# A change to a kernel

A Trainium2 kernel in raw Bass for eight cores. Each change is traced through the code before it is run; then its result is given, and at the end why.

## The inputs

From the reference program:

~~~python
kernel_name = 'mk_recurrent_d1_jaxref_r8_1c3831'
~~~

The reference program's inputs, by name, type and shape, before any split over the cores:

~~~text
L0_attn_x: float32 [32, 256, 128]
L0_attn_rel_pos: float32 [16, 256]
L0_attn_in_proj_w: float32 [384, 128]
L0_attn_in_proj_b: float32 [384]
L0_attn_out_w: float32 [128, 128]
L0_attn_out_b: float32 [128]
L0_attn_w1: float32 [512, 128]
L0_attn_b1: float32 [512]
L0_attn_w2: float32 [128, 512]
L0_attn_b2: float32 [128]
L0_attn_ln1_g: float32 [128]
L0_attn_ln1_b: float32 [128]
L0_attn_ln2_g: float32 [128]
L0_attn_ln2_b: float32 [128]
L0_ffn_W_r: float32 [128, 128]
L0_ffn_W_k: float32 [128, 128]
L0_ffn_W_v: float32 [128, 128]
L0_ffn_mu_r: float32 [128]
L0_ffn_mu_k: float32 [128]
~~~

## The kernel

This version passes the check below. Parts that the changes do not touch are left out, as marked.

~~~python
from contextlib import ExitStack
import numpy as np
import concourse.bass as bass
from concourse import mybir
CORES = 8
ALL_BATCHES, SEQ, EMB, HEADS = 32, 256, 128, 16
BATCHES = ALL_BATCHES // CORES
PAIRS = BATCHES // 2
LAST, LATE = BATCHES - 1, BATCHES - 2
HEAD_DIM = EMB // HEADS
TILE = 128
TT = SEQ // TILE
HIDDEN = 4 * EMB
FT = HIDDEN // TILE
EPS = 1e-5
BOTH_SCALE, BOTH_OFFSET = 1 + EPS, EPS * EPS
MASKED = -1e30
QSCALE = HEAD_DIM ** -0.5
HALF = HEADS // 2
GROUP = 4
ROWS = 32
GROUPS = HEADS // GROUP
ALL_GROUPS = BATCHES * GROUPS
SCORES = TILE + SEQ
UNITS = 3
SQUARE = 32
TURN_LAG = 1
VALUE_LAG = 2
CHAIN = 5
THIRD_BY_VECTOR = (1, 4, 8, 11, 12)
HELD = 4
WARM_PRODUCTS = 11
HOLD_PRODUCTS = 4
C_ID = 0
C_WQ = C_ID + EMB
C_WK_ATT = C_WQ + EMB
C_BQ = C_WK_ATT + EMB
C_BK = C_BQ + 1
# ... lines 39 to 42 left out
C_MR = C_L2 + 1
C_MK = C_MR + 1
C_BV = C_MK + 1
C_B1 = C_BV + 1
C_MASK = C_B1 + FT
C_MIX = C_MASK + GROUPS
C_WV_ATT = C_MIX
C_WR = C_WV_ATT + EMB
C_WK = C_WR + EMB
C_WV = C_WK + EMB
C_MLP = C_WV + EMB
C_WO = C_MLP
C_W1 = C_WO + EMB
C_W2 = C_W1 + HIDDEN
C_BO = C_W2 + HIDDEN
C_B2 = C_BO + EMB
C_ALL = C_B2 + EMB
F32 = mybir.dt.float32
BF16 = mybir.dt.bfloat16
ALU = mybir.AluOpType
ACT = mybir.ActivationFunctionType
def group_heads(grp):
    return [grp // 2 * HALF + 2 * j + grp % 2 for j in range(GROUP)]
def first_step(b):
    return (b + 1) * GROUPS - 1 + VALUE_LAG
def gated_block(nc, x, consts, rel_qk, out):
    with ExitStack() as ctx:
        def sb(name, shape, dt=F32):
            return ctx.enter_context(nc.sbuf_tensor(name, shape, dt))
        def sem(name):
            return ctx.enter_context(nc.semaphore(name))
# ... lines 74 to 86 left out
        xn0 = sb("xn0", [128, BATCHES, TT, EMB])
        xh = sb("xh", [128, 2, TT, EMB])
        xn0T = sb("xn0T", [128, BATCHES, SEQ + 1])
        xn1T = sb("xn1T", [128, BATCHES, SEQ])
        vst = sb("vst", [128, BATCHES, TT, HEADS, 32])
# ... lines 92 to 122 left out
        bank = {name: ctx.enter_context(nc.psum_tensor(name, [128, 512], F32))
                for name in ("psS0", "psS1", "psS2", "psS3", "psB0", "psB1", "psP", "psQ")}
        s_x = [sem(f"s_xin{b}") for b in range(BATCHES)]
        s_cqk, s_cmix, s_cmlp = sem("s_cqk"), sem("s_cmix"), sem("s_cmlp")
        s_relA = [sem(f"s_relA{grp}") for grp in range(GROUPS)]
        s_bq, s_fill, s_vfill, s_idle = sem("s_bq"), sem("s_fill"), sem("s_vfill"), sem("s_idle")
        s_stats, s_mv, s_lna, s_rstd = sem("s_stats"), sem("s_mv"), sem("s_lna"), sem("s_rstd")
        s_negmean, s_xh = sem("s_negmean"), sem("s_xh")
        s_xn0 = [sem(f"s_xnorm{b}") for b in range(BATCHES)]
        s_xhps, s_xn0ps, s_xn1T, s_xn0T = sem("s_xhps"), sem("s_xn0ps"), sem("s_xn1T"), sem("s_xn0T")
        s_qps, s_kaps, s_q = sem("s_qps"), sem("s_kaps"), sem("s_q")
        s_kT, s_first, s_km = sem("s_kT"), sem("s_first"), sem("s_km")
# ... lines 135 to 144 left out
        s_xb, s_x1, s_st2, s_mv2 = sem("s_xb"), sem("s_x1"), sem("s_st2"), sem("s_mv2")
        s_var2, s_ln2, s_mean2 = sem("s_var2"), sem("s_ln2"), sem("s_mean2")
        s_xh2, s_x1b = sem("s_xh2"), sem("s_x1b")
        s_x2Tps, s_xmT, s_upps = sem("s_x2Tps"), sem("s_xmT"), sem("s_upps")
        s_h, s_hv = sem("s_h"), sem("s_hv")
        s_dnps, s_gy, s_gated, s_base = sem("s_dnps"), sem("s_gy"), sem("s_gated"), sem("s_base")
        s_halves = sem("s_halves")
        s_yo = [sem(f"s_yo{b}") for b in range(BATCHES)]
        s_out = [sem(f"s_out{b}") for b in range(BATCHES)]
        def col(c):
            return cst[:, c:c + 1]
        def spread(c):
            return cst[:, c:c + EMB].unsqueeze(1).to_broadcast([128, TT, EMB])
        def thirds(g):
            by_vector = sum(done <= g for done in THIRD_BY_VECTOR)
            return (s_again2, by_vector) if g in THIRD_BY_VECTOR else (s_less2, g + 1 - by_vector)
        def fourths(g):
            return (s_last3, 1) if g == ALL_GROUPS - 1 else (s_less3, g + 1)
        def chains(s):
            return [(b, s - first_step(b)) for b in range(BATCHES) if -2 <= s - first_step(b) <= CHAIN]
        XH_BANK = ["psB0", "psQ", "psP", "psP"]
        XN0_BANK = ["psP", "psQ", "psP", "psP"]
        QK_BANK = [None, "psQ", "psB1", "psB1"]
        V_BANK = ["psP", "psP"]
        MIX_K_BANK = ["psP", "psP"]
        MIX_R_BANK = ["psQ", "psB1"]
        MIX_Y_BANK = ["psQ", "psB1"]
        BIAS_BANK = "psQ"
        ATTEND_BANK = ["psP", "psQ", "psP", "psS0"]
        MIDDLE_BANK = ["psP", "psP", "psP"]
        UP_BANK = [("psP", "psQ"), ("psP", "psQ"), ("psS1", "psS2")]
        DOWN_BANK = ["psP", "psP", "psP"]
        LAST_MIDDLE_BANK = ["psS3", "psB1"]
        LAST_UP_BANK = [("psS0", "psS1"), ("psS2", "psB0")]
        LAST_DOWN_BANK = ["psQ", "psS3"]
        def q_source(b):
            return bank["psQ" if b == 0 else QK_BANK[b]][:, 0:SEQ]
        def k_source(b):
            return bank["psB1"][:, 0:SEQ] if b == 0 else bank[QK_BANK[b]][:, SEQ:2 * SEQ]
        block = ctx.enter_context(nc.Block())
        @block.sync
        def _(sp):
            xv = x.rearrange("b (t p) e -> b p t e", p=TILE)
            ov = out.rearrange("b (t p) e -> b p t e", p=TILE)
            def load_x(b):
                sp.dma_start(xin[:, b], xv[b]).then_inc(s_x[b], 16)
            def load_rel(grp):
                rows = slice(grp * GROUP, (grp + 1) * GROUP)
                sp.dma_start(relA[:, rows], rel_qk[:, rows]).then_inc(s_relA[grp], 16)
            def store_out(b):
                sp.wait_ge(s_yo[b], 1)
                sp.dma_start(ov[b], yo[:, b % 2]).then_inc(s_out[b], 16)
            def store_half(b, t):
                sp.wait_ge(s_halves, t + 1)
                sp.dma_start(ov[b, :, t], yo[:, b % 2, t]).then_inc(s_out[b], 16)
            load_x(0)
            sp.dma_start(cst[:, 0:C_MIX], consts[:, 0:C_MIX]).then_inc(s_cqk, 16)
            load_x(1)
            load_rel(0)
            load_x(2)
            load_x(3)
            sp.dma_start(cst[:, C_MIX:C_MLP], consts[:, C_MIX:C_MLP]).then_inc(s_cmix, 16)
            for grp in range(1, GROUPS):
                load_rel(grp)
            sp.dma_start(cst[:, C_MLP:C_ALL], consts[:, C_MLP:C_ALL]).then_inc(s_cmlp, 16)
            for b in range(LAST):
                store_out(b)
            for t in range(TT):
                store_half(LAST, t)
            for b in range(BATCHES):
                sp.wait_ge(s_out[b], 16 * TT if b == LAST else 16)
        @block.gpsimd
        def _(pool):
            def power(b0, b1, n):
                pool.wait_ge(s_lna, n)
                nc.gpsimd.tensor_tensor(rstd[:, :, b0:b1], lna[:, :, b0:b1], neghalf[:, :, b0:b1],
                                        ALU.pow).then_inc(s_rstd, 1)
            def norm0(b):
                pool.wait_ge(s_rstd, min(b + 2, 4))
                pool.wait_ge(s_negmean, min(b + 1, 3))
                for t in range(TT):
                    ins = nc.gpsimd.tensor_scalar(xn0[:, b, t], xin[:, b, t], negmean[:, b, t:t + 1],
                                                  rstd[:, 0, b, t:t + 1], ALU.add, ALU.mult)
                ins.then_inc(s_xn0[b], 1)
            def keys_apart(b):
                first = 0 if b else 1
                pool.wait_ge(s_kT, b + 1)
                shape = [128, GROUPS - first, SEQ]
                nc.gpsimd.tensor_tensor(kM[:, b, first:GROUPS], kT[:, b].unsqueeze(1).to_broadcast(shape),
                                        cst[:, C_MASK + first:C_MASK + GROUPS].unsqueeze(2).to_broadcast(shape),
                                        ALU.mult).then_inc(s_km, 1)
            def differences(p):
                pool.wait_ge(s_xn0T, 2 * p + 2)
                if p:
                    pool.wait_ge(s_xk, p)
                    pool.wait_ge(s_xr, p)
                both = slice(2 * p, 2 * p + 2)
                nc.gpsimd.tensor_tensor(dx[:], xn0T[:, both, 1:SEQ + 1], xn0T[:, both, 0:SEQ],
                                        ALU.subtract).then_inc(s_dx, 1)
            def square(p):
                pool.wait_ge(s_krelu, p + 1)
                nc.gpsimd.tensor_tensor(krelu[:], krelu[:], krelu[:], ALU.mult).then_inc(s_kact, 1)
            def less_max(g, j0, j1, done):
                pool.wait_ge(s_max, GROUP * g + j1)
                for t, keys in enumerate((slice(0, TILE), slice(TILE, SCORES))):
                    rows = score[:, g % 2, j0:j1, keys]
                    top = negmax[:, GROUP * g + j0:GROUP * g + j1, t].unsqueeze(2).to_broadcast(list(rows.shape))
                    ins = nc.gpsimd.tensor_tensor(rows, top, rows, ALU.subtract)
                ins.then_inc(done, 1)
            def residual(b):
                pool.wait_ge(s_bo, 1)
                pool.wait_ge(s_xn0[b], 1)
                if b:
                    pool.wait_ge(s_x1, TT * b)
                bias = bo[:].unsqueeze(1).to_broadcast([128, TT, EMB])
                nc.gpsimd.tensor_tensor(xb[:], xn0[:, b], bias, ALU.add).then_inc(s_xb, 1)
            def power2(b):
                pool.wait_ge(s_var2, b + 1)
                nc.gpsimd.tensor_tensor(lnb[:, 1], lnb[:, 0], neghalf[:, 0, 0], ALU.pow).then_inc(s_ln2, 1)
            def norm2(b):
                nc.gpsimd.tensor_scalar(lnb[:, 2], mv2[:, :, 0], -1.0, 1.0, ALU.mult, ALU.mult).then_inc(s_mean2, 1)
                pool.wait_ge(s_ln2, b + 1)
                pool.wait_ge(s_mean2, b + 1)
                if b:
                    pool.wait_ge(s_x2Tps, b)
                for t in range(TT):
                    ins = nc.gpsimd.tensor_scalar(xh2[:, t], x1[:, b % 2, t], lnb[:, 2, t:t + 1],
                                                  lnb[:, 1, t:t + 1], ALU.add, ALU.mult)
                ins.then_inc(s_xh2, 1)
            def without_down(b):
                pool.wait_ge(s_cmlp, 16)
                pool.wait_ge(s_x1, TT * (b + 1))
                nc.gpsimd.tensor_tensor(x1b[:], x1[:, b % 2], spread(C_B2), ALU.add).then_inc(s_x1b, 1)
                pool.wait_ge(s_x1b, b + 1)
                pool.wait_ge(s_gate, b // 2 + 1)
                nc.gpsimd.tensor_tensor(gated[:], x1b[:], gate[:, b].rearrange("p (t e) -> p t e", t=TT),
                                        ALU.mult).then_inc(s_gated, 1)
                pool.wait_ge(s_gated, b + 1)
                nc.gpsimd.tensor_tensor(base[:, b % 2], gated[:], xin[:, b], ALU.add).then_inc(s_base, 1)
            def finish(b):
                pool.wait_ge(s_gy, b + 1)
                pool.wait_ge(s_base, b + 1)
                if b >= 2:
                    pool.wait_ge(s_out[b - 2], 16)
                nc.gpsimd.tensor_tensor(yo[:, b % 2], gy[:], base[:, b % 2], ALU.add).then_inc(s_yo[b], 1)
            nc.gpsimd.memset(neghalf[:], -0.5).then_inc(s_fill, 1)
            nc.gpsimd.memset(xn0T[:, :, 0:1], 0.0).then_inc(s_fill, 1)
            nc.gpsimd.memset(vst[:, 1:BATCHES], 0.0).then_inc(s_fill, 1)
            pool.wait_ge(s_fill, 3)
            pool.wait_ge(s_vfill, 1)
            for i in (1, 0):
                pool.wait_ge(s_lna, 1)
                nc.gpsimd.tensor_tensor(rstd[:, i, 0], lna[:, i, 0], neghalf[:, i, 0], ALU.pow).then_inc(s_rstd, 1)
            for gg in range(2):
                column = vst[:].rearrange("p s t (m g) w -> p (s t m) g w", g=2)[:, :, gg, 16 + 8 * gg:17 + 8 * gg]
                nc.gpsimd.memset(column, 1.0).then_inc(s_fill, 1)
            power(1, 2, 2)
            norm0(1)
            pool.wait_ge(s_cqk, 16)
            keys_apart(0)
            for s in range(ALL_GROUPS):
                if s in (6, 10):
                    keys_apart(s // GROUPS + 1)
                if s in (7, 11):
                    power2(s // GROUPS - 1)
                    norm2(s // GROUPS - 1)
                if s < ALL_GROUPS - 1:
                    less_max(s, 0, 2, s_less01)
                else:
                    less_max(s, 0, 1, s_less01)
                    less_max(s, 3, 4, s_last3)
                if s == 0:
                    power(2, BATCHES, 3)
                if s == 1:
                    norm0(2)
                    norm0(3)
                if s == 2:
                    differences(0)
                    keys_apart(1)
                if s == 5:
                    square(0)
                if s == 7:
                    differences(1)
                if s == 8:
                    without_down(0)
                if s == 11:
                    square(1)
                if s == 12:
                    without_down(1)
                    finish(0)
                if s == 14:
                    finish(1)
                if s in (5, 9, 13):
                    residual(s // GROUPS - 1)
            power2(LATE)
            norm2(LATE)
            residual(LAST)
            without_down(LATE)
            power2(LAST)
            pool.wait_ge(s_xh2, LAST + TT)
            without_down(LAST)
            finish(LATE)
        @block.scalar
        def _(act):
            def turned(b):
                act.wait_ge(s_xhps, b + 1)
                if b:
                    act.wait_ge(s_xn0ps, b + 1)
                nc.scalar.activation(xn1T[:, b], bank[XH_BANK[b]][:, 0:SEQ], ACT.Identity, scale=col(C_G1),
                                     bias=col(C_L1)).then_inc(s_xn1T, 1)
            def turned0(b):
                act.wait_ge(s_fill, 2)
                act.wait_ge(s_xn0ps, b + 1)
                nc.scalar.activation(xn0T[:, b, 1:SEQ + 1], bank[XN0_BANK[b]][:, SEQ:2 * SEQ],
                                     ACT.Copy).then_inc(s_xn0T, 1)
            def queries(b):
                act.wait_ge(s_qps, b + 1)
                if b:
                    act.wait_ge(s_kaps, b + 1)
                nc.scalar.activation(qT[:, b], q_source(b), ACT.Identity, scale=QSCALE, bias=bqs[:]).then_inc(s_q, 1)
            def keys(b):
                nc.scalar.activation(kT[:, b], k_source(b), ACT.Identity, bias=col(C_BK)).then_inc(s_kT, 1)
            def values(p):
                act.wait_ge(s_vps, p + 1)
                dst = vst[:, 2 * p:2 * p + 2].rearrange("p s t h w -> p (s t h w)")
                dst = bass.AP(dst.tensor, dst.offset,
                              [list(dst.ap[0]), [64, 2 * TT * HEADS // 2], [32 + HEAD_DIM, 2], [1, HEAD_DIM]])
                nc.scalar.activation(dst, bank[V_BANK[p]][:].rearrange("p (m g w) -> p m g w", g=2, w=HEAD_DIM),
                                     ACT.Copy).then_inc(s_v, 1)
            def relu_k(p):
                act.wait_ge(s_kps, p + 1)
                if p:
                    act.wait_ge(s_yps, p)
                nc.scalar.activation(krelu[:], bank[MIX_K_BANK[p]][:], ACT.Relu, scale=0.5).then_inc(s_krelu, 1)
            def tanh_r(p):
                act.wait_ge(s_rps, p + 1)
                nc.scalar.activation(thr[:, p], bank[MIX_R_BANK[p]][:], ACT.Tanh, scale=0.5).then_inc(s_thr, 1)
            def tanh_y(p):
                act.wait_ge(s_y2, p + 1)
                if p:
                    act.wait_ge(s_gate, p)
                nc.scalar.activation(thy[:], thr[:, p], ACT.Tanh).then_inc(s_thy, 1)
            def less_max(g, j, done):
                n = GROUP * g + j
                act.wait_ge(s_max, n + 1)
                for t, keys in enumerate((slice(0, TILE), slice(TILE, SCORES))):
                    rows = score[:, g % 2, j, keys]
                    ins = nc.scalar.activation(rows, rows, ACT.Identity, scale=-1.0, bias=negmax[:, n, t:t + 1])
                ins.then_inc(done, 1)
            def exponentiate(g, i):
                act.wait_ge(s_turned, UNITS * g + i + 1)
                if g >= HELD:
                    act.wait_ge(s_pv, g // 2 - 1)
                nc.scalar.activation(prob[:, g % HELD, i], bank[f"psB{i % 2}"][:], ACT.Exp).then_inc(s_prob, 1)
            def take_middle(b):
                act.wait_ge(s_x2Tps, b + 1)
                if b:
                    act.wait_ge(s_upps, 2 * b)
                nc.scalar.activation(xmT[:], bank[MIDDLE_BANK[b]][:, 0:SEQ], ACT.Identity, scale=col(C_G2),
                                     bias=col(C_L2)).then_inc(s_xmT, 1)
            def hidden(b, i):
                act.wait_ge(s_upps, 2 * b + i + 1)
                if b:
                    act.wait_ge(s_dnps, b)
                ps = bank[UP_BANK[b][i]]
                for j in range(2):
                    k = 2 * i + j
                    ins = nc.scalar.activation(hT[:, k], ps[:, j * SEQ:(j + 1) * SEQ], ACT.Relu, bias=col(C_B1 + k))
                ins.then_inc(s_h, 1)
            act.wait_ge(s_fill, 1)
            nc.scalar.activation(warm[:], neghalf[:, 0, 0, 0:1], ACT.Exp)
            act.wait_ge(s_cqk, 16)
            turned(0)
            act.wait_ge(s_bq, 1)
            queries(0)
            act.wait_ge(s_kaps, 1)
            act.wait_ge(s_first, 1)
            keys(0)
            for s in range(ALL_GROUPS):
                g = s - TURN_LAG
                if s == 0:
                    turned0(0)
                    turned(1)
                    turned0(1)
                if s == 4:
                    turned(3)
                    turned0(3)
                if s == 5:
                    tanh_r(0)
                if s == 6:
                    queries(2)
                    keys(2)
                if s == 8:
                    take_middle(0)
                if s == 9:
                    hidden(0, 1)
                if s == 10:
                    queries(3)
                    keys(3)
                if s == 12:
                    tanh_r(1)
                    take_middle(1)
                if s == 13:
                    hidden(1, 1)
                if g >= 0:
                    exponentiate(g, 0)
                    if s == 10:
                        relu_k(1)
                    exponentiate(g, 1)
# ... lines 454 to 458 left out
                if s == 14:
                    tanh_y(1)
                if s == ALL_GROUPS - 1:
                    less_max(s, 1, s_last1)
                if s not in THIRD_BY_VECTOR:
                    less_max(s, 2, s_less2)
                if s == 1:
                    act.wait_ge(s_fill, 5)
                    values(0)
                if s == 4:
                    relu_k(0)
                if s == 8:
                    hidden(0, 0)
                if s == 12:
                    hidden(1, 0)
                if g >= 0 and s % 2 == 0:
                    exponentiate(g, 2)
                if s < ALL_GROUPS - 1:
                    less_max(s, 3, s_less3)
                if s % 2 == 1:
                    exponentiate(g, 2)
                if s == 2:
                    turned(2)
                    turned0(2)
                if s == 5:
                    values(1)
            for i in range(UNITS):
                exponentiate(ALL_GROUPS - 1, i)
            take_middle(LATE)
            hidden(LATE, 0)
            hidden(LATE, 1)
            act.wait_ge(s_upps, 2 * LAST)
            for t in range(TT):
                act.wait_ge(s_x2Tps, LAST + t + 1)
                nc.scalar.activation(xmT[:, t * TILE:(t + 1) * TILE], bank[LAST_MIDDLE_BANK[t]][:, 0:TILE], ACT.Identity,
                                     scale=col(C_G2), bias=col(C_L2)).then_inc(s_xmT, 1)
            act.wait_ge(s_dnps, LAST)
            for t in range(TT):
                act.wait_ge(s_upps, 2 * LAST + 2 * t + 1)
                for k in range(2):
                    ins = nc.scalar.activation(hT[:, k, t * TILE:(t + 1) * TILE],
                                               bank[LAST_UP_BANK[t][0]][:, k * TILE:(k + 1) * TILE], ACT.Relu,
                                               bias=col(C_B1 + k))
                ins.then_inc(s_h, 1)
        @block.vector
        def _(dve):
            def token_stats(b):
                dve.wait_ge(s_x[b], 16)
                for t in range(TT):
                    ins = nc.vector.bn_stats(stats[:, b, t], xin[:, b, t])
                ins.then_inc(s_stats, 1)
            def token_means(b):
                dve.wait_ge(s_stats, b + 1)
                for t in range(TT):
                    ins = nc.vector.bn_aggr(mv[:, b, t], stats[:, b, t])
                ins.then_inc(s_mv, 1)
            def norm_args(b0, b1):
                dve.wait_ge(s_mv, b1)
                v = mv[:, b0:b1, :, 1]
                nc.vector.tensor_scalar(lna[:, 1, b0:b1], v, BOTH_SCALE, BOTH_OFFSET, ALU.mult, ALU.add)
                nc.vector.tensor_scalar(lna[:, 0, b0:b1], v, EPS, None, ALU.add).then_inc(s_lna, 1)
                nc.vector.tensor_scalar(negmean[:, b0:b1], mv[:, b0:b1, :, 0], -1.0, None,
                                        ALU.mult).then_inc(s_negmean, 1)
            def norm1(b):
                if b >= 2:
                    dve.wait_ge(s_xhps, b - 1)
                for t in range(TT):
                    ins = nc.vector.tensor_scalar(xh[:, b % 2, t], xin[:, b, t], mv[:, b, t, 0:1],
                                                  rstd[:, 1, b, t:t + 1], ALU.subtract, ALU.mult)
                ins.then_inc(s_xh, 1)
            def first_keys(g0, g1):
                dve.wait_ge(s_kaps, 1)
                shape = [128, g1 - g0, SEQ]
                nc.vector.scalar_tensor_tensor(out=kM[:, 0, g0:g1], in0=k_source(0).unsqueeze(1).to_broadcast(shape),
                                               scalar=col(C_BK),
                                               in1=cst[:, C_MASK + g0:C_MASK + g1].unsqueeze(2).to_broadcast(shape),
                                               op0=ALU.add, op1=ALU.mult).then_inc(s_first, 1)
            def mix(p, dst, c, done, used):
                both = slice(2 * p, 2 * p + 2)
                dve.wait_ge(s_dx, p + 1)
                if p:
                    dve.wait_ge(used, p)
                nc.vector.scalar_tensor_tensor(out=dst[:], in0=dx[:], scalar=col(c), in1=xn0T[:, both, 0:SEQ],
                                               op0=ALU.mult, op1=ALU.add).then_inc(done, 1)
            def product(p):
                dve.wait_ge(s_yps, p + 1)
                dve.wait_ge(s_thr, p + 1)
                nc.vector.scalar_tensor_tensor(out=thr[:, p], in0=thr[:, p], scalar=1.0, in1=bank[MIX_Y_BANK[p]][:],
                                               op0=ALU.add, op1=ALU.mult).then_inc(s_y2, 1)
            def gates(p):
                dve.wait_ge(s_thy, p + 1)
                nc.vector.scalar_tensor_tensor(out=gate[:, 2 * p:2 * p + 2].rearrange("p b n -> p (b n)"), in0=thy[:],
                                               scalar=1.0, in1=thr[:, p], op0=ALU.add, op1=ALU.mult).then_inc(s_gate, 1)
# ... lines 552 to 564 left out
            def less_max(g, j, done):
                n = GROUP * g + j
                dve.wait_ge(s_max, n + 1)
                for t, keys in enumerate((slice(0, TILE), slice(TILE, SCORES))):
                    ins = nc.vector.scalar_tensor_tensor(
                        out=score[:, g % 2, j, keys], in0=bank[f"psS{j}"][:, keys], scalar=negmax[:, n, t:t + 1],
                        in1=relA[:, n % HEADS, SEQ - (t + 1) * TILE:SEQ], op0=ALU.add, op1=ALU.add)
                ins.then_inc(done, 1)
            def turn_heads(b, u):
                dve.wait_ge(s_pv, 2 * b + u + 1)
                nc.vector.transpose(heads[:, u].rearrange("p n i g w -> p (n i g w)"),
                                    bank["psQ"][:, 0:SEQ]).then_inc(s_heads, 1)
            def normalise(b, u):
                dve.wait_ge(s_heads, 2 * b + u + 1)
                nc.vector.reciprocal(rsum[:, u], heads[:, u, :, 1, :, 0]).then_inc(s_rsum, 1)
                dve.wait_ge(s_rsum, 2 * b + u + 1)
                nc.vector.tensor_tensor(
                    on[:, :, u], heads[:, u, :, 0],
                    rsum[:, u].unsqueeze(3).to_broadcast([128, SEQ // SQUARE, 2, HEAD_DIM]), ALU.mult).then_inc(s_on, 1)
            def turn_back(b):
                dve.wait_ge(s_on, 2 * b + 2)
                if b:
                    dve.wait_ge(s_attps, b)
                nc.vector.transpose(onT[:], on[:].rearrange("p n u g w -> p (n u g w)")).then_inc(s_onT, 1)
            def add_biases():
                dve.wait_ge(s_bvps, 1)
                nc.vector.tensor_tensor(bo[:], bank[BIAS_BANK][:, 0:EMB], cst[:, C_BO:C_BO + EMB],
                                        ALU.add).then_inc(s_bo, 1)
            def middle_stats(b):
# ... lines 594 to 597 left out
                for t in range(TT):
                    nc.vector.tensor_tensor(x1[:, b % 2, t], bank[ATTEND_BANK[b]][:, t * EMB:(t + 1) * EMB],
                                            xb[:, t], ALU.add).then_inc(s_x1, 1)
                for t in range(TT):
# ... lines 602 to 611 left out
            def last_norm2():
                dve.wait_ge(s_ln2, BATCHES)
                dve.wait_ge(s_x2Tps, LAST)
                for t in range(TT):
                    nc.vector.tensor_scalar(xh2[:, t], x1[:, LAST % 2, t], mv2[:, t, 0:1], lnb[:, 1, t:t + 1],
                                            ALU.subtract, ALU.mult).then_inc(s_xh2, 1)
            def gate_down(b):
                dve.wait_ge(s_dnps, b + 1)
                dve.wait_ge(s_gate, b // 2 + 1)
                if b:
                    dve.wait_ge(s_yo[b - 1], 1)
                ps = bank[DOWN_BANK[b]]
                nc.vector.tensor_tensor(gy[:], ps[:, 0:SEQ].rearrange("p (t e) -> p t e", t=TT),
                                        gate[:, b].rearrange("p (t e) -> p t e", t=TT), ALU.mult).then_inc(s_gy, 1)
# ... lines 626 to 630 left out
            dve.wait_ge(s_rstd, 1)
            norm1(0)
            dve.wait_ge(s_cqk, 16)
            nc.vector.tensor_scalar(bqs[:], col(C_BQ), QSCALE, None, ALU.mult).then_inc(s_bq, 1)
# ... lines 635 to 638 left out
            for t in range(TT):
                ins = nc.vector.tensor_scalar(xn0[:, 0, t], xin[:, 0, t], mv[:, 0, t, 0:1], rstd[:, 0, 0, t:t + 1],
                                              ALU.subtract, ALU.mult)
            ins.then_inc(s_xn0[0], 1)
            first_keys(0, 1)
            dve.wait_ge(s_rstd, 3)
            norm1(1)
            for s in range(ALL_GROUPS):
                for j in range(GROUP):
                    row_max(s * GROUP + j)
                if s in THIRD_BY_VECTOR:
                    less_max(s, 2, s_again2)
                if s == ALL_GROUPS - 1:
                    middle_stats(LATE)
                for b, at in chains(s):
                    if at == -2:
                        turn_heads(b, 0)
                        normalise(b, 0)
                    if at == 0:
                        turn_heads(b, 1)
                        normalise(b, 1)
                        turn_back(b)
                    if at == 1 and b < LATE:
                        middle_stats(b)
                if s == 10:
                    gate_down(0)
                if s == 13:
                    gate_down(1)
                if s == 0:
                    for b in range(2, BATCHES):
                        token_stats(b)
                    for b in range(2, BATCHES):
                        token_means(b)
                    norm_args(2, BATCHES)
                if s == 1:
                    dve.wait_ge(s_rstd, 4)
                    norm1(2)
                if s == 2:
                    add_biases()
                    norm1(3)
                if s == 3:
                    mix(0, xkT, C_MK, s_xk, s_kps)
                    mix(0, xrT, C_MR, s_xr, s_rps)
                if s == 6:
                    product(0)
                if s == 8:
                    gates(0)
                    mix(1, xkT, C_MK, s_xk, s_kps)
                if s == 9:
                    mix(1, xrT, C_MR, s_xr, s_rps)
                if s == 12:
                    product(1)
                if s == 15:
                    gates(1)
            turn_heads(LAST, 1)
            normalise(LAST, 1)
            turn_back(LAST)
            middle_stats(LAST)
            last_norm2()
            gate_down(LATE)
            dve.wait_ge(s_dnps, LAST)
            for t in range(TT):
                dve.wait_ge(s_upps, 2 * LAST + 2 * t + 2)
                for k in range(2, FT):
                    ins = nc.vector.tensor_scalar(hT[:, k, t * TILE:(t + 1) * TILE],
                                                  bank[LAST_UP_BANK[t][1]][:, (k - 2) * TILE:(k - 1) * TILE],
                                                  col(C_B1 + k), 0.0, ALU.add, ALU.max)
                ins.then_inc(s_hv, 1)
# ... lines 707 to 709 left out
            for t in range(TT):
                dve.wait_ge(s_dnps, LAST + t + 1)
                nc.vector.tensor_tensor(gy[:, t], bank[LAST_DOWN_BANK[t]][:, 0:EMB],
                                        gate[:, LAST, t * EMB:(t + 1) * EMB], ALU.mult).then_inc(s_gy, 1)
                dve.wait_ge(s_gy, LAST + t + 1)
                nc.vector.tensor_tensor(yo[:, LAST % 2, t], gy[:, t], base[:, LAST % 2, t],
                                        ALU.add).then_inc(s_halves, 1)
        @block.tensor
        def _(pe):
            released = {}
            def claim(name, *by):
                for done, value in released.get(name, ()):
                    pe.wait_ge(done, value)
                released[name] = by
                return bank[name]
            def turn(dst, src):
                return nc.tensor.transpose(dst, src, ident)
            def weights(c, n=EMB):
                return cst[:, c:c + n]
            def keep_warm(n):
                for _ in range(n):
                    nc.tensor.matmul(bank["psS3"][:], idle[:, 0:128], idle[:], start=True, stop=True)
            def turn_normed(b):
                if b:
                    ps = claim(XH_BANK[b], (s_xn1T, b + 1), (s_xn0T, b + 1))
                else:
                    ps = claim(XH_BANK[b], (s_xn1T, b + 1))
                pe.wait_ge(s_xh, b + 1)
                for t in range(TT):
                    ins = turn(ps[:, t * TILE:(t + 1) * TILE], xh[:, b % 2, t])
                ins.then_inc(s_xhps, 1)
            def turn_normed0(b):
                ps = bank[XN0_BANK[b]] if b else claim(XN0_BANK[b], (s_xn0T, 1))
                pe.wait_ge(s_xn0[b], 1)
                for t in range(TT):
                    ins = turn(ps[:, SEQ + t * TILE:SEQ + (t + 1) * TILE], xn0[:, b, t])
                ins.then_inc(s_xn0ps, 1)
            def project_qk(b):
                if b == 0:
                    claim("psQ", (s_q, 1))
                    claim("psB1", (s_first, 1), (s_kT, 1))
                else:
                    claim(QK_BANK[b], (s_q, b + 1), (s_kT, b + 1))
                pe.wait_ge(s_xn1T, b + 1)
                nc.tensor.matmul(k_source(b), weights(C_WK_ATT), xn1T[:, b], start=True, stop=True).then_inc(s_kaps, 1)
                nc.tensor.matmul(q_source(b), weights(C_WQ), xn1T[:, b], start=True, stop=True).then_inc(s_qps, 1)
            def project_v(p):
                ps = claim(V_BANK[p], (s_v, p + 1))
                pe.wait_ge(s_cmix, 16)
                pe.wait_ge(s_xn1T, 2 * p + 2)
                for n in range(2 * TT):
                    b, t = 2 * p + n // TT, n % TT
                    ins = nc.tensor.matmul(ps[:, n * EMB:(n + 1) * EMB], xn1T[:, b, t * TILE:(t + 1) * TILE],
                                           weights(C_WV_ATT), start=True, stop=True)
                ins.then_inc(s_vps, 1)
            def mix_k(p):
                ps = claim(MIX_K_BANK[p], (s_krelu, p + 1))
                pe.wait_ge(s_xk, p + 1)
                nc.tensor.matmul(ps[:], weights(C_WK), xkT[:], start=True, stop=True).then_inc(s_kps, 1)
            def mix_r(p):
                ps = claim(MIX_R_BANK[p], (s_thr, p + 1))
                pe.wait_ge(s_xr, p + 1)
                for n in range(2 * TT):
                    ins = nc.tensor.matmul(ps[:, n * EMB:(n + 1) * EMB],
                                           xrT[:, n // TT, n % TT * TILE:(n % TT + 1) * TILE], weights(C_WR),
                                           start=True, stop=True)
                ins.then_inc(s_rps, 1)
            def mix_y(p):
                ps = claim(MIX_Y_BANK[p], (s_y2, p + 1))
                pe.wait_ge(s_kact, p + 1)
                for n in range(2 * TT):
                    ins = nc.tensor.matmul(ps[:, n * EMB:(n + 1) * EMB], krelu[:, n * TILE:(n + 1) * TILE],
                                           weights(C_WV), start=True, stop=True)
                ins.then_inc(s_yps, 1)
            def scores(g):
# ... lines 785 to 793 left out
                for j in range(GROUP):
                    rows = slice(ROWS * j, ROWS * (j + 1))
                    if j == 2 and g in THIRD_BY_VECTOR:
                        ps = claim("psS2", thirds(g))
                    else:
                        ps = claim(f"psS{j}", (s_max, GROUP * g + j + 1))
                    nc.tensor.matmul(ps[:, 0:TILE], qT[rows, b, 0:TILE], kM[rows, b, grp, 0:TILE], start=True, stop=True)
                for j in range(GROUP):
                    rows = slice(ROWS * j, ROWS * (j + 1))
                    nc.tensor.matmul(bank[f"psS{j}"][:, TILE:SCORES], qT[rows, b, TILE:SEQ], kM[rows, b, grp, :],
                                     start=True, stop=True).then_inc(s_sps, 1)
            def turn_scores(g, i):
                ps = claim(f"psB{i % 2}", (s_prob, UNITS * g + i + 1))
                if i == 0:
                    pe.wait_ge(s_less01, g + 1)
                    if g == ALL_GROUPS - 1:
                        pe.wait_ge(s_last1, 1)
                if i == 1:
                    for done, value in (thirds(g), fourths(g)):
                        pe.wait_ge(done, value)
                for n in range(GROUP):
                    if i == 2:
                        rows = score[:, g % 2, n, SEQ:SCORES]
                    else:
                        rows = score[:, g % 2, 2 * i + n // 2, n % 2 * TILE:(n % 2 + 1) * TILE]
                    ins = turn(ps[:, n * TILE:(n + 1) * TILE], rows)
                ins.then_inc(s_turned, 1)
            def weigh_values(p):
                b, u = p // 2, p % 2
                ps = claim("psQ", (s_heads, p + 1))
                if u == 0:
                    pe.wait_ge(s_v, b // 2 + 1)
                for gg in range(2):
                    g = 2 * p + gg
                    pe.wait_ge(s_prob, UNITS * (g + 1))
                    for kt in range(TT):
                        for j in range(GROUP):
                            w = vst[:, b, kt, group_heads(g % GROUPS)[j], :]
                            if kt == 0:
                                o = ps[ROWS * j:ROWS * (j + 1), 0:SEQ]
                                pr = prob[:, g % HELD, j // 2, (j % 2) * SEQ:(j % 2 + 1) * SEQ]
                            else:
                                o = ps[ROWS * j:ROWS * (j + 1), TILE:SEQ]
                                pr = prob[:, g % HELD, 2, j * TILE:(j + 1) * TILE]
                            ins = nc.tensor.matmul(o, w, pr, start=(gg == 0 and kt == 0),
                                                   stop=(gg == 1 and kt == 1), skip_group_check=True)
                ins.then_inc(s_pv, 1)
            def weigh_bias():
                ps = claim(BIAS_BANK, (s_bo, 1))
                pe.wait_ge(s_cmlp, 16)
                nc.tensor.matmul(ps[:, 0:EMB], col(C_BV).to_broadcast([128, TILE]), weights(C_WO), start=True,
                                 stop=True).then_inc(s_bvps, 1)
            def attend(b):
                ps = claim(ATTEND_BANK[b], (s_x1, TT * (b + 1)))
                pe.wait_ge(s_onT, b + 1)
                pe.wait_ge(s_cmlp, 16)
                for t in range(TT):
                    ins = nc.tensor.matmul(ps[:, t * EMB:(t + 1) * EMB], onT[:, t * TILE:(t + 1) * TILE],
                                           weights(C_WO), start=True, stop=True)
                ins.then_inc(s_attps, 1)
            def turn_middle(b):
                ps = claim(MIDDLE_BANK[b], (s_xmT, b + 1))
                pe.wait_ge(s_xh2, b + 1)
                for t in range(TT):
                    ins = turn(ps[:, t * TILE:(t + 1) * TILE], xh2[:, t])
                ins.then_inc(s_x2Tps, 1)
            def up(b, i):
                ps = claim(UP_BANK[b][i], (s_h, 2 * b + i + 1))
                pe.wait_ge(s_xmT, b + 1)
                for j in range(2):
                    ins = nc.tensor.matmul(ps[:, j * SEQ:(j + 1) * SEQ], weights(C_W1 + (2 * i + j) * TILE), xmT[:],
                                           start=True, stop=True)
                ins.then_inc(s_upps, 1)
            def down_half(b, t):
                ps = claim(DOWN_BANK[b], (s_gy, b + 1)) if t == 0 else bank[DOWN_BANK[b]]
                for k in range(FT):
                    if k % 2 == 0:
                        pe.wait_ge(s_h, 2 * b + k // 2 + 1)
                    ins = nc.tensor.matmul(ps[:, t * EMB:(t + 1) * EMB], hT[:, k, t * TILE:(t + 1) * TILE],
                                           weights(C_W2 + k * EMB), start=(k == 0), stop=(k == FT - 1))
                if t == TT - 1:
                    ins.then_inc(s_dnps, 1)
            def last_turn(t):
                ps = claim(LAST_MIDDLE_BANK[t], (s_xmT, LAST + t + 1))
                pe.wait_ge(s_xh2, LAST + t + 1)
                turn(ps[:, 0:TILE], xh2[:, t]).then_inc(s_x2Tps, 1)
            def last_up(t, i):
                ps = claim(LAST_UP_BANK[t][i])
                pe.wait_ge(s_xmT, LAST + t + 1)
                for k in range(2):
                    ins = nc.tensor.matmul(ps[:, k * TILE:(k + 1) * TILE], weights(C_W1 + (2 * i + k) * TILE),
                                           xmT[:, t * TILE:(t + 1) * TILE], start=True, stop=True)
                ins.then_inc(s_upps, 1)
            def last_down(t):
                ps = claim(LAST_DOWN_BANK[t])
                for k in range(FT):
                    if k == 0:
                        pe.wait_ge(s_h, 2 * LAST + t + 1)
                    if k == 2:
                        pe.wait_ge(s_hv, t + 1)
                    ins = nc.tensor.matmul(ps[:, 0:EMB], hT[:, k, t * TILE:(t + 1) * TILE], weights(C_W2 + k * EMB),
                                           start=(k == 0), stop=(k == FT - 1))
                ins.then_inc(s_dnps, 1)
            pe.wait_ge(s_idle, 1)
            keep_warm(WARM_PRODUCTS)
            pe.wait_ge(s_cqk, 16)
            turn_normed(0)
            project_qk(0)
            for s in range(ALL_GROUPS):
                scores(s)
                if s >= TURN_LAG:
                    turn_scores(s - TURN_LAG, 0)
                    turn_scores(s - TURN_LAG, 1)
                if s % 2 == 1 and s >= 3:
                    weigh_values((s - 3) // 2)
                    turn_scores(s - TURN_LAG, 2)
                if s == 0:
                    turn_normed0(0)
                    turn_normed(1)
                    turn_normed0(1)
                    project_qk(1)
                if s == 1:
                    project_v(0)
                if s in (2, 3):
                    turn_normed(s)
                    turn_normed0(s)
                if s == 4:
                    mix_k(0)
                if s == 5:
                    project_v(1)
                if s in (6, 10, 14):
                    attend(s // GROUPS - 1)
                if s in (7, 11):
                    turn_middle(s // GROUPS - 1)
                if s in (8, 12):
                    up(s // GROUPS - 2, 0)
                if s == 9:
                    mix_k(1)
                if s == 1 or s % 2 == 0 and s:
                    turn_scores(s - TURN_LAG, 2)
                if s == 2:
                    weigh_bias()
                if s == 4:
                    mix_r(0)
                if s == 5:
                    project_qk(2)
                if s == 6:
                    mix_y(0)
                if s in (8, 12):
                    up(s // GROUPS - 2, 1)
                if s == 9:
                    project_qk(3)
                if s == 10:
                    down_half(0, 0)
                    down_half(0, 1)
                if s == 13:
                    down_half(1, 0)
                    down_half(1, 1)
                if s == 11:
                    mix_r(1)
                if s == 12:
                    mix_y(1)
            g = ALL_GROUPS - 1
            for i in range(UNITS):
                turn_scores(g, i)
            turn_middle(LATE)
# ... lines 960 to 973 left out
def kernel(**inputs):
# ... lines 975 to 977 left out
    def t(w):
        return np.ascontiguousarray(w.T)
    def row(v):
        return np.tile(v[None, :], (128, 1))
    def column(v):
        return v[:, None]
    by_tile = np.array([group_heads(grp) for grp in range(GROUPS)])
    order = (by_tile.T[:, :, None] * HEAD_DIM + np.arange(HEAD_DIM)).reshape(-1)
    mask = (np.arange(EMB)[:, None] // HEAD_DIM % GROUPS == np.arange(GROUPS)[None, :]).astype(np.float32)
    w_q, w_k, w_v = a["L0_attn_in_proj_w"].reshape(3, EMB, EMB)
    b_q, b_k, b_v = a["L0_attn_in_proj_b"].reshape(3, EMB)
    turned = np.arange(EMB).reshape(2, GROUP, 2, HEAD_DIM).transpose(1, 0, 2, 3).reshape(-1)
    w2 = t(a["L0_attn_w2"]).reshape(FT, TILE, EMB).transpose(1, 0, 2).reshape(TILE, HIDDEN)
    consts = np.ascontiguousarray(np.concatenate([
        np.eye(128, dtype=np.float32), t(w_q[order]), t(w_k[order]), column(b_q[order]), column(b_k[order]),
        column(a["L0_attn_ln1_g"]), column(a["L0_attn_ln1_b"]), column(a["L0_attn_ln2_g"]),
        column(a["L0_attn_ln2_b"]), column(a["L0_ffn_mu_r"]), column(a["L0_ffn_mu_k"]), column(b_v[turned]),
        t(a["L0_attn_b1"].reshape(FT, TILE)), mask,
        t(w_v), t(a["L0_ffn_W_r"]), t(a["L0_ffn_W_k"]), t(a["L0_ffn_W_v"]),
        t(a["L0_attn_out_w"])[turned], t(a["L0_attn_w1"]), w2, row(a["L0_attn_out_b"]), row(a["L0_attn_b2"])], axis=1))
    rel = np.concatenate([np.full((HEADS, TILE), MASKED, np.float32), a["L0_attn_rel_pos"][:, :SEQ]], axis=1)
    i, j = np.arange(TILE)[:, None], np.arange(SEQ)[None, :]
# ... lines 1000 to 1003 left out
    args = [nc.dram_tensor("in_x", (BATCHES, SEQ, EMB), F32, kind="ExternalInput").ap()]
    args += [nc.dram_tensor(name, v.shape, F32, kind="ExternalInput").ap() for name, v in shared.items()]
    args.append(nc.dram_tensor("out_0", (BATCHES, SEQ, EMB), F32, kind="ExternalOutput").ap())
    gated_block(nc, *args)
    r = _run(nc, [{"in_x": x[c * BATCHES:(c + 1) * BATCHES], **shared} for c in range(CORES)],
             core_ids=list(range(CORES)))
    return np.concatenate([r.results[c]["out_0"] for c in range(CORES)], axis=0)
~~~

## The check

Each version is built for the chip and then run in the instruction-level simulator with its race detector on. The run must end, and the outputs must be finite and agree with the reference within bounds. A version can fail by a data race, a semaphore race, a deadlock, NaN or inf, wrong values, a read of memory that it has not written, or a refusal by the build. The simulator fills memory that was never written with NaN and refuses most reads of bytes that still belong to an earlier tile.

## Change 1, to the kernel above

~~~diff
--- before.py
+++ after.py
@@ -163,7 +163,7 @@
         def chains(s):
             return [(b, s - first_step(b)) for b in range(BATCHES) if -2 <= s - first_step(b) <= CHAIN]
         XH_BANK = ["psB0", "psQ", "psP", "psP"]
-        XN0_BANK = ["psP", "psQ", "psP", "psP"]
+        XN0_BANK = ["psP", "psP", "psP", "psP"]
         QK_BANK = [None, "psQ", "psB1", "psB1"]
         V_BANK = ["psP", "psP"]
         MIX_K_BANK = ["psP", "psP"]
@@ -177,6 +177,8 @@
         LAST_MIDDLE_BANK = ["psS3", "psB1"]
         LAST_UP_BANK = [("psS0", "psS1"), ("psS2", "psB0")]
         LAST_DOWN_BANK = ["psQ", "psS3"]
+        def xn0_cols(b):
+            return slice(SEQ, 2 * SEQ) if b else slice(0, SEQ)
         def q_source(b):
             return bank["psQ" if b == 0 else QK_BANK[b]][:, 0:SEQ]
         def k_source(b):
@@ -314,12 +316,13 @@
                     less_max(s, 0, 1, s_less01)
                     less_max(s, 3, 4, s_last3)
                 if s == 0:
+                    differences(0)
+                if s == 1:
                     power(2, BATCHES, 3)
-                if s == 1:
+                if s == 2:
                     norm0(2)
                     norm0(3)
-                if s == 2:
-                    differences(0)
+                if s == 3:
                     keys_apart(1)
                 if s == 5:
                     square(0)
@@ -348,7 +351,7 @@
         def _(act):
             def turned(b):
                 act.wait_ge(s_xhps, b + 1)
-                if b:
+                if b >= 2:
                     act.wait_ge(s_xn0ps, b + 1)
                 nc.scalar.activation(xn1T[:, b], bank[XH_BANK[b]][:, 0:SEQ], ACT.Identity, scale=col(C_G1),
                                      bias=col(C_L1)).then_inc(s_xn1T, 1)
@@ -357,6 +360,11 @@
                 act.wait_ge(s_xn0ps, b + 1)
                 nc.scalar.activation(xn0T[:, b, 1:SEQ + 1], bank[XN0_BANK[b]][:, SEQ:2 * SEQ],
                                      ACT.Copy).then_inc(s_xn0T, 1)
+            def turned0_first():
+                act.wait_ge(s_fill, 2)
+                act.wait_ge(s_xn0ps, 2)
+                nc.scalar.activation(xn0T[:, 0:2, 1:SEQ + 1], bank["psP"][:].rearrange("p (b n) -> p b n", b=2),
+                                     ACT.Copy).then_inc(s_xn0T, 2)
             def queries(b):
                 act.wait_ge(s_qps, b + 1)
                 if b:
@@ -423,13 +431,11 @@
             for s in range(ALL_GROUPS):
                 g = s - TURN_LAG
                 if s == 0:
-                    turned0(0)
                     turned(1)
-                    turned0(1)
-                if s == 4:
+                    turned0_first()
+                if s == 5:
                     turned(3)
                     turned0(3)
-                if s == 5:
                     tanh_r(0)
                 if s == 6:
                     queries(2)
@@ -477,7 +483,7 @@
                     less_max(s, 3, s_less3)
                 if s % 2 == 1:
                     exponentiate(g, 2)
-                if s == 2:
+                if s == 3:
                     turned(2)
                     turned0(2)
                 if s == 5:
@@ -664,21 +670,20 @@
                     gate_down(0)
                 if s == 13:
                     gate_down(1)
-                if s == 0:
+                if s == 1:
                     for b in range(2, BATCHES):
                         token_stats(b)
                     for b in range(2, BATCHES):
                         token_means(b)
                     norm_args(2, BATCHES)
-                if s == 1:
+                if s == 2:
                     dve.wait_ge(s_rstd, 4)
                     norm1(2)
-                if s == 2:
-                    add_biases()
-                    norm1(3)
                 if s == 3:
                     mix(0, xkT, C_MK, s_xk, s_kps)
+                    norm1(3)
                     mix(0, xrT, C_MR, s_xr, s_rps)
+                    add_biases()
                 if s == 6:
                     product(0)
                 if s == 8:
@@ -730,7 +735,7 @@
                 for _ in range(n):
                     nc.tensor.matmul(bank["psS3"][:], idle[:, 0:128], idle[:], start=True, stop=True)
             def turn_normed(b):
-                if b:
+                if b >= 2:
                     ps = claim(XH_BANK[b], (s_xn1T, b + 1), (s_xn0T, b + 1))
                 else:
                     ps = claim(XH_BANK[b], (s_xn1T, b + 1))
@@ -739,10 +744,10 @@
                     ins = turn(ps[:, t * TILE:(t + 1) * TILE], xh[:, b % 2, t])
                 ins.then_inc(s_xhps, 1)
             def turn_normed0(b):
-                ps = bank[XN0_BANK[b]] if b else claim(XN0_BANK[b], (s_xn0T, 1))
+                ps = bank[XN0_BANK[b]] if b else claim(XN0_BANK[b], (s_xn0T, 2))
                 pe.wait_ge(s_xn0[b], 1)
                 for t in range(TT):
-                    ins = turn(ps[:, SEQ + t * TILE:SEQ + (t + 1) * TILE], xn0[:, b, t])
+                    ins = turn(ps[:, xn0_cols(b)][:, t * TILE:(t + 1) * TILE], xn0[:, b, t])
                 ins.then_inc(s_xn0ps, 1)
             def project_qk(b):
                 if b == 0:
@@ -908,15 +913,12 @@
                     weigh_values((s - 3) // 2)
                     turn_scores(s - TURN_LAG, 2)
                 if s == 0:
+                    turn_normed(1)
                     turn_normed0(0)
-                    turn_normed(1)
                     turn_normed0(1)
                     project_qk(1)
                 if s == 1:
                     project_v(0)
-                if s in (2, 3):
-                    turn_normed(s)
-                    turn_normed0(s)
                 if s == 4:
                     mix_k(0)
                 if s == 5:
@@ -931,10 +933,13 @@
                     mix_k(1)
                 if s == 1 or s % 2 == 0 and s:
                     turn_scores(s - TURN_LAG, 2)
-                if s == 2:
+                if s == 3:
                     weigh_bias()
                 if s == 4:
                     mix_r(0)
+                if s in (3, 4):
+                    turn_normed(s - 1)
+                    turn_normed0(s - 1)
                 if s == 5:
                     project_qk(2)
                 if s == 6:
~~~

### Trace

1. The hunks, in order.
 - `XN0_BANK[1]` moves from psQ to psP.
 - New `xn0_cols(b)`: columns 0:256 for b = 0, else 256:512.
 - Pool: `differences(0)` moves from s=2 to 0, `power(2, BATCHES, 3)` from 0 to 1, `norm0(2)`/`norm0(3)` from 1 to 2, `keys_apart(1)` from 2 to 3.
 - ACT: `turned(1)` loses its s_xn0ps wait. `turned0_first` copies all of psP into `xn0T[:, 0:2, 1:257]` and adds 2 to s_xn0T. `turned(3)`/`turned0(3)` move from s=4 to 5, `turned(2)`/`turned0(2)` from 2 to 3.
 - DVE: statistics of batches 2 and 3 move from s=0 to 1, `norm1(2)` from 1 to 2, `norm1(3)` and `add_biases` from 2 to 3.
 - PE: `turn_normed(1)` releases psQ by s_xn1T alone. `turn_normed0(0)` claims psP with (s_xn0T, 2). The s=0 order changes, the turns of batches 2 and 3 move to s=3 and 4, and `weigh_bias` moves to s=3.

2. PSUM at s=0. PE runs `turn_normed(1)`: psQ was claimed by `project_qk(0)` with (s_q, 1), so the claim waits for that read. It writes psQ 0:256 and raises s_xhps to 2. `turn_normed0(0)` then writes psP 0:256, and `turn_normed0(1)` writes psP 256:512, raising s_xn0ps to 1 and 2. Could `turned(1)` read psQ while PE writes there? PE's next two writes go to psP, and `project_qk(1)` claims psQ, waiting for s_xn1T >= 2, which `turned(1)` itself raises. The dropped wait protected a psQ write that is no longer made.

3. `turned0_first` reads both halves of psP. `act.wait_ge(s_xn0ps, 2)` covers both transposes, because PE matmuls complete in program order by the Trainium skill's PSUM page. The view `"p (b n) -> p b n"` with b=2 has shape [128,2,256], like the destination, and places batch 0 at 0:256, as `xn0_cols(0)` does. 512 fp32 is one bank, readable by ScalarE. The next psP writer, `project_v(0)`, waits for s_xn0T >= 2. No read meets a write there.

4. Does the +2 break a count? After it s_xn0T is 2, then `turned0(2)` gives 3 and `turned0(3)` gives 4. `differences(0)` waits 2, `turn_normed(2)` releases at 3, `turn_normed(3)` at 4, `differences(1)` waits 4. All thresholds agree, and ACT is the only incrementer. The Trainium skill's overview says compute semaphores increment by 1. That bullet does not name a refusal by the builder of a compute increment of 2, so some build risk stays open; the arithmetic itself is right.

5. Bytes of xn0T. Column 0 of each batch comes from Pool's memset; the copy crosses column 257 in its span but not in its elements. `act.wait_ge(s_fill, 2)` orders it after that memset in any case. `differences(0)` reads columns 0:257 of batches 0 and 1 after s_xn0T >= 2 and after Pool's own `s_fill, 3` wait. The bytes are written.

6. Could `differences(0)` at Pool s=0 stall in a ring? It needs ACT's first two actions at s=0, which need PE's s=0 turns. These need s_xh 2 (DVE, before its loop) and s_xn0[0], s_xn0[1] (DVE, and Pool's `norm0(1)` before its loop). Pool has already issued `less_max(0, 0, 2, s_less01)`, so `turn_scores(0, 0)` is not held by it. No ring. The first reader of dx, `mix(0, ...)` at DVE s=3, waits s_dx 1.

7. Statistics chain. DVE s=1 raises s_lna to 3 and s_negmean to 3 after DMA waits only. Pool s=1 `power` waits s_lna 3 and raises s_rstd to 4 (two, then `power(1, 2, 2)`, then this). DVE s=2 waits s_rstd 4 and runs `norm1(2)` with s_xhps >= 1, the turn that read xh slot 0. Pool s=2 `norm0(2)` and `norm0(3)` wait s_rstd 4 and s_negmean 3. `norm1(3)` at DVE s=3 waits s_xhps >= 2, the turn of slot 1 at PE s=0. Every slot reuse is ordered.

8. psQ at s=3. PE runs `weigh_values(0)`, which claims psQ after `project_qk(1)`'s (s_q, 2) and (s_kT, 2), and later `weigh_bias`, whose claim waits s_heads >= 1. Does DVE reach `turn_heads(0, 0)` before `add_biases`? `first_step(0)` = 4 - 1 + 2 = 5, so at s=3 `at` is -2, and the chain loop stands ahead of `if s == 3`. It waits s_pv 1, already issued by PE. Then `add_biases` waits s_bvps 1 and raises s_bo. `mix_r(0)` at PE s=4 claims psQ with s_bo 1, and `weigh_values(1)` at s=5 waits s_thr 1. The order is acyclic.

9. psP at s=3 to 5.
 - PE s=3: `turn_normed(2)` waits s_v 1 (`values(0)`, ACT s=1); it and `turn_normed0(2)` need s_xh 3 and s_xn0[2], both from s=2.
 - ACT s=3: `turned(2)` and `turned0(2)` come after `exponentiate(2, 2)`, whose transpose PE issued before `weigh_bias`.
 - PE s=4: `mix_k(0)` waits s_xn1T 3, s_xn0T 3 and s_xk 1. ACT s=4 `relu_k(0)` frees the bank by s_krelu 1. After `turn_scores(3, 2)` and `mix_r(0)`, `turn_normed(3)` claims it.
 - ACT s=5: `turned(3)` waits s_xhps 4 and s_xn0ps 4, then `turned0(3)`, then `tanh_r(0)` on s_rps 1.
 - PE s=5: `weigh_values(1)` waits for that s_thr, then `project_v(1)` waits s_xn1T 4 and s_xn0T 4.
 Each wait is met by work placed earlier on the other queue. `turned` for b >= 2 keeps the s_xn0ps wait, so ACT does not read psP 0:256 while PE writes 256:512.

10. `keys_apart(1)` at Pool s=3 waits s_kT 2. The call of `keys(1)` falls in lines left out of ACT's loop, and the waits of `scores` are left out too. The producer matmul still ends PE's s=0 work, and batch 1 is first scored at s=4, after this Pool step. The printed lines show no cycle.

11. Late consumers. `residual(0)` at Pool s=5 waits s_bo 1, raised at DVE s=3. `square(0)` at s=5 waits s_krelu 1. `differences(1)` at s=7 waits s_xn0T 4 and both mix counts. `project_qk(2)` at PE s=5 waits s_xn1T 3. All are reached in time.

12. Weighing. No certain fault was found. The riskiest new access is the whole-bank psP read in `turned0_first`, closed by `act.wait_ge(s_xn0ps, 2)` before it and the claim (s_xn0T, 2) after it. The remaining doubt is the increment by 2 and the few hidden lines. The forecast is a pass.

Verdict before the run: it passes the check (chance of passing: 86 in 100).

### Result

The version passed the check. It also gave the right result on a Trainium2 chip.

## Why change 1 passed

A near version failed with a data race:

~~~text
PsumBankConflict: PSUM bank conflict (core 0): Activation READ(psP) and the earlier PE WRITE(psP) both use PSUM bank 6, partitions 0-31, and nothing orders them: the earlier instruction is PE instruction #29 and engine Activation is only synchronized with PE instructions through #27.
Prior Instruction I-1120 :  PE Matmult out=[dt.float32@psP_set+128:[[512, 128], [1, 128]]] in=[dt.float32@cst_set:[[2321, 128], [1, 128]], dt.float32@xn0_set+384:[[1024, 128], [1, 128]]] start_tensor_calc=True stop_tensor_calc=True is_transpose=True tile_size=(128, 128) tile_position=(0, 0)  update:S[s_xn0ps]++1
[cut]
~~~

From that version to this one:

~~~diff
--- before.py
+++ after.py
@@ -179,5 +179,5 @@
         LAST_DOWN_BANK = ["psQ", "psS3"]
         def xn0_cols(b):
-            return slice(0, SEQ) if b == 1 else slice(SEQ, 2 * SEQ)
+            return slice(SEQ, 2 * SEQ) if b else slice(0, SEQ)
         def q_source(b):
             return bank["psQ" if b == 0 else QK_BANK[b]][:, 0:SEQ]
@@ -359,6 +359,11 @@
                 act.wait_ge(s_fill, 2)
                 act.wait_ge(s_xn0ps, b + 1)
-                nc.scalar.activation(xn0T[:, b, 1:SEQ + 1], bank[XN0_BANK[b]][:, xn0_cols(b)],
+                nc.scalar.activation(xn0T[:, b, 1:SEQ + 1], bank[XN0_BANK[b]][:, SEQ:2 * SEQ],
                                      ACT.Copy).then_inc(s_xn0T, 1)
+            def turned0_first():
+                act.wait_ge(s_fill, 2)
+                act.wait_ge(s_xn0ps, 2)
+                nc.scalar.activation(xn0T[:, 0:2, 1:SEQ + 1], bank["psP"][:].rearrange("p (b n) -> p b n", b=2),
+                                     ACT.Copy).then_inc(s_xn0T, 2)
             def queries(b):
                 act.wait_ge(s_qps, b + 1)
@@ -428,6 +433,5 @@
                 if s == 0:
                     turned(1)
-                    turned0(0)
-                    turned0(1)
+                    turned0_first()
                 if s == 5:
                     turned(3)
~~~

The easiest place to break is bank psP at s=0, which now takes both `turn_normed0(0)` (columns 0:256) and `turn_normed0(1)` (columns 256:512). ScalarE must not read psP until both have finished. `turned0_first` ensures this with `act.wait_ge(s_xn0ps, 2)`, then reads the whole bank once. `project_v(0)`, the next psP writer, is held by the claim `(s_xn0T, 2)`.

The near version called `turned0(0)` and `turned0(1)` separately. The first waited only for s_xn0ps 1, so ScalarE could read batch 0's half while PE still wrote batch 1's. The message shows this: PE #29 writes `psP_set+128` from `xn0_set+384` (batch 1, t=1), while Activation is synchronized only through #27. The message does not name the reading call, but it must be `turned0(0)`: #29 itself raises s_xn0ps to 2, and `turned0(1)` waits for 2. The columns were disjoint; the conflict is over the bank.

The deciding rule is the Trainium skill's PSUM page: two engines may not access one bank and quadrant at once, even at disjoint columns. The message agrees. The starting kernel was protected by separate banks, with `turned0(0)` reading psP and `turn_normed0(1)` writing psQ. The column swap in `xn0_cols` puts the halves in batch order for the single copy. The near version was not run on a chip.

The trace in hindsight. The forecast was right. Step 3 decided it, with the wait for 2 and the claim on s_xn0T 2.

Step 2, "PE's next two writes go to psP": two calls, but four transposes, since TT = 2.

Step 5, "crosses column 257 in its span": each batch has columns 0 to 256; flat element 257 is batch 1's column 0.

Step 7, "after DMA waits only": `token_means` also waits on s_stats and `norm_args` on s_mv.

None of these changes the outcome. Step 10 rested on left-out lines for `keys(1)` and `scores`. The result settles step 4's doubt: the build accepts a compute increment of 2, and the chip run gave the right result with it.

To carry over. When two batches' PE results move into one PSUM bank and quadrant, and PE does not wait for the other engine's read between them, check that the other engine's first read waits for the last of these writes into that bank, not just for the columns it reads, and that the next writer waits for that read.
